# A change to a kernel

A Trainium2 kernel in Tile for eight cores. Each change is traced through the code before it is run; then its result is given, and at the end why.

## The kernel

This version passes the check below. Parts that the changes do not touch are left out, as marked.

~~~python
import numpy as np
from concourse import mybir, bass
from concourse.masks import make_identity
from concourse.replica_groups import get_cc_xor_peer_info
F32 = mybir.dt.float32
I32 = mybir.dt.int32
BF = mybir.dt.bfloat16
OP = mybir.AluOpType
AF = mybir.ActivationFunctionType
AX = mybir.AxisListType
ALL = [list(range(8))]
CORES = ("core_a", "core_b", "hbm")
MAGIC = 12582912.0
LIMIT = 79
TWO_PI = float(2 * np.pi)
TAGS = {"txn": "a2a_s", "kabs": "sin_", "slowl": "gin1", "slow": "u4", "ptC0": "u0", "ptA0": "u2", "ptB1": "u1", "ptC1": "u4", "gj0": "wqn", "gj1": "wqn", "gj2": "wqn", "gr0": "xsq", "ktm": "dwt", "xin": "rcx",  "gr1": "rope",
        "tokscr": "wall", "vt": "gin1", "q6": "g1", "gin0": "wqx", "gin1": "gin1", "gin2": "wqx", "gq0": "u2", "gq1": "ptC2", "gq2": "u0", "s1n": "h2b", "s2n": "res", "cpt": "attn"}
def input_shard_spec():
    return {
        "x": (None, CORES, None, None),
        "txt": (CORES, None, None),
        "L0_tok_log_dt": (CORES,),
        "L0_tok_B_ri": (CORES, None, None),
        "L0_tok_inv_A_real": (CORES, None),
        "L0_tok_A_imag": (CORES, None),
        "L0_ffn_w1": (CORES, None),
        "L0_ffn_w2": (None, CORES),
    }
def rope_tables():
    d = np.arange(16)
    theta = (1.0 / 10000.0 ** (2.0 * (np.arange(8, dtype=np.float32)) / 16)).astype(np.float32)
    m = np.arange(320, dtype=np.float32)[None, :] * theta[d // 2][:, None]
    c, s = np.cos(m), np.sin(m)
    even = (d % 2 == 0)[:, None]
    spm = np.where(even, -s, s)
    s2 = np.where(even, s, -s)
    tq = np.tile(np.concatenate([c, s2]), (4, 1))
    k1 = np.tile(np.concatenate([c, c]), (4, 1))
    k2 = np.tile(np.concatenate([spm, s2]), (4, 1))
    return np.ascontiguousarray(np.stack([tq, k1, k2], 1).astype(np.float32))
def slow_tables():
    t = np.zeros((128, 258), np.float32)
    for g in range(4):
        for d in range(16):
            t[32 * g + d, 32 * g + d] = 1
            t[32 * g + 16 + (d ^ 1), 32 * g + d] = 1
            t[32 * g + d, 128] = 1
        t[32 * g + 16, 129] = 1
    t[:, 130:258] = np.triu(np.full((128, 128), -1e30, np.float32), 1)
    return t
# ... lines 51 to 64 left out
def body(tc, nc, ins, out, sb, psc, pmm, ppv, l_d, rope_d, slow_d):
    V, S, P, T, D = nc.vector, nc.scalar, nc.gpsimd, nc.tensor, nc.sync
    def tile(shape, dt, name):
        return sb.tile(shape, dt, name=name, tag=TAGS.get(name, name))
    def mmt(shape, dt, name="mm"):
        return pmm.tile(shape, dt, name=name, tag="mm")
    def mul(e, o, a, b):
        e.tensor_tensor(o, a, b, OP.mult)
    sin_ = tile([12, 5, 128], BF, "sin_")
    bri = tile([12, 256], BF, "bri")
    ldt = tile([12, 2], BF, "ldt")
    xin = tile([96, 256], BF, "xin")
    lrow = tile([128, 32], F32, "lrow")
    wqn = tile([128, 4, 512], BF, "wqn")
    wkn = tile([128, 4, 128], BF, "wkn")
    wvn = tile([128, 4, 128], BF, "wvn")
    won = tile([128, 4, 512], BF, "won")
    txt = tile([128, 512], BF, "txt")
    rope = tile([128, 3, 320], F32, "rope")
    w1n = tile([128, 2, 512], BF, "w1n")
    w2n = tile([128, 4, 256], BF, "w2n")
    b1r = tile([128, 2048], BF, "b1r")
    b2r = tile([128, 512], BF, "b2r")
    D.dma_start(out=sin_[:, 1, :], in_=ins["L0_tok_inv_A_real"].rearrange("(a b) n -> a (b n)", b=2))
    S.dma_start(out=sin_[:, 2, :], in_=ins["L0_tok_A_imag"].rearrange("(a b) n -> a (b n)", b=2))
    D.dma_start(out=ldt[:], in_=ins["L0_tok_log_dt"].rearrange("(a b) -> a b", b=2))
    S.dma_start(out=bri[:], in_=ins["L0_tok_B_ri"].rearrange("(a b) n r -> a (b n r)", b=2))
    D.dma_start(out=lrow[:], in_=l_d[:, :])
    S.dma_start(out=xin[:], in_=ins["x"].rearrange("c (a b) n r -> (c a) (b n r)", b=2))
# ... lines 94 to 103 left out
    csq = tile([128, 1024], BF, "csq")
    csk = tile([128, 640], BF, "csk")
# ... lines 106 to 111 left out
    ones = tile([128, 128], BF, "ones")
# ... lines 113 to 121 left out
    dmy = tile([128, 2], F32, "dmy")
# ... lines 123 to 126 left out
    identf = tile([128, 128], F32, "identf")
    V.tensor_copy(identf[:], ident[:])
    def warm(n):
        w = ppv.tile([128, 2, 512], F32, name="warm", tag="pv")
        for _ in range(n):
            T.matmul(w[:, 0, :].rearrange("p (a b) -> p a b", a=4), ident[:], ones[:, None, :].to_broadcast([128, 4, 128]),
                     start=True, stop=True)
# ... lines 134 to 165 left out
    tsc = tile([128, 8, 32, 12], F32, "tokscr")
# ... lines 167 to 179 left out
    txn = tile([128, 512], BF, "txn")
    trs = tile([128, 2], F32, "trs")
    wqx = tile([128, 4, 2, 4, 4, 2, 16], BF, "wqx")
    S.activation(tsn, tf, AF.Sin, scale=TWO_PI)
    S.activation(tcs, ta, AF.Sin, scale=-TWO_PI, bias=halfpi[:])
# ... lines 185 to 188 left out
    cpt = tile([128, 4, 8, 12], F32, "cpt")
# ... lines 190 to 203 left out
    dwt = tile([128, 2, 16, 12], F32, "dwt")
# ... lines 205 to 208 left out
    vt = tile([128, 4, 8, 8, 12], BF, "vt")
# ... lines 210 to 224 left out
    q6 = tile([128, 4, 8, 8, 12], BF, "q6")
# ... lines 226 to 237 left out
    a2a_s = tile([128, 8, 4, 12, 2], BF, "a2a_s")
# ... lines 239 to 242 left out
    for p12 in range(2):
        P.tensor_copy(wkx[:, :, p12, :, p12, :], wk4)
        wkd = wkx[:, :, p12, :, 1 - p12, :].rearrange("p k g (e t) -> p k g e t", t=2)
        for t in range(2):
            P.tensor_copy(wkd[:, :, :, :, t], wks[:, :, :, :, 1 - t])
    xT = tile([128, 4, 320], BF, "xT")
    xsq = tile([128, 4, 320], BF, "xsq")
    ws = tile([128, 2064], BF, "ws")
    s1n = tile([128, 2, 512], BF, "s1n")
    s2n = tile([128, 4, 256], BF, "s2n")
    wsm = tile([128, 2], F32, "wsm")
    wk2 = wkx[:].rearrange("p k a g u d -> p k (a g u d)")
    wq2 = wqx[:].rearrange("p k j i g u d -> p k j (i g u d)")
    csv = csk[:, 512:640]
    def wprep(src, dst):
        pt = mmt([128, 4, 128], BF, "pt")
        for k in range(4):
            T.transpose(pt[:, k, :], src(k), ident[:])
        S.copy(dst, pt[:])
    def wprep1():
        for hf in range(2):
            wprep(lambda k: s1n[:, hf, k * 128:(k + 1) * 128],
                  ws[:, 0:1024].rearrange("p (k o) -> p k o", k=4)[:, :, hf * 128:(hf + 1) * 128])
    def wprep2():
        for o in range(2):
            wprep(lambda k: s2n[:, k, o * 128:(o + 1) * 128],
                  ws[:, 1024 + o * 512:1024 + (o + 1) * 512].rearrange("p (k o) -> p k o", k=4))
    def colsum(c):
        if c == 0:
            cps = psc.tile([128, 2, 512], F32, name="cps", tag="sc")
            for k in range(4):
                T.matmul(cps[0:1, 0, :], ones[:, 0:1], wk2[:, k, :], start=(k == 0), stop=(k == 3))
                T.matmul(cps[0:1, 1, 0:128], ones[:, 0:1], wvn[:, k, :], start=(k == 0), stop=(k == 3))
            S.mul(csk[0:1, :], cps[0:1].rearrange("p a b -> p (a b)")[:, 0:640], -1.0 / 512)
        else:
            cpq = mmt([128, 512], F32, "cpq")
            for k in range(4):
                T.matmul(cpq[0:1, :], ones[:, 0:1], wqn[:, k, :], start=(k == 0), stop=(k == 3))
            for j in range(2):
                for u in range(2):
                    S.mul(csq[0:1, j * 512:(j + 1) * 512].rearrange("p (i g u d) -> p i g u d", i=4, g=4, u=2)[:, :, :, u, :],
                          cpq[0:1, 256 * j:256 * j + 256].rearrange("p (g i d) -> p i g d", g=4, i=4), -1.0 / 512)
    rcol = tile([128, 3], F32, "rcol")
    rk4 = tile([128, 3], F32, "rk4")
    tq = tile([128, 320], F32, "tq")
    qT = tile([128, 2, 4, 320], BF, "qT")
    kT = tile([128, 2, 320], BF, "kT")
    ktm = tile([128, 2, 320], BF, "ktm")
    ktn = tile([128, 2, 320], BF, "ktn")
    va = tile([128, 2, 8, 17], BF, "va")
    vb = tile([128, 8, 2, 17], BF, "vb")
# ... lines 294 to 296 left out
    P.memset(vb[64:128, :, 1, 16:17], 1.0)
    dgf = tile([128, 3, 128], F32, "dgf")
    def kproj(s0, n):
        s = slice(s0, s0 + n)
        pk = psc.tile([128, 2, 2, 256], F32, name="pk", tag="sc")
        for p12 in range(2):
            for j in range(2):
                for k in range(4):
                    T.matmul(pk[:, p12, j, 0:n], wk2[:, k, p12 * 256 + j * 128:p12 * 256 + j * 128 + 128], xT[:, k, s],
                             start=(k == 0 and j == 0), stop=False, skip_group_check=True)
        return pk
    def qproj(s0, n, j):
        s = slice(s0, s0 + n)
        pq = psc.tile([128, 4, 256], F32, name="pq", tag="sc")
        for i in range(4):
            for k in range(4):
                T.matmul(pq[:, i, 0:n], wq2[:, k, j, i * 128:i * 128 + 128], xT[:, k, s],
                         start=(k == 0 and i % 2 == 0), stop=(k == 3), skip_group_check=True)
        return pq
    def vproj(k0, kn, hf, pr):
        ks = slice(k0, k0 + kn)
        for k in range(4):
            T.matmul(pr[hf:hf + kn, 0:128], xT[:, k, ks], wvn[:, k, :], start=(k == 0), stop=False, skip_group_check=True)
        if k0 < 192:
            T.matmul(pr[hf:hf + kn, 0:128], mrow[:, ks], csv, start=False, stop=True, skip_group_check=True)
    ts_ = slice(192, 320)
    rbs = tile([128, 320], F32, "rbs")
    S.activation(s1n[:], w1n[:], AF.Sign)
    S.activation(s2n[:], w2n[:], AF.Sign)
    tx_ps = mmt([128, 4, 128], BF, "txp")
    for k in range(4):
        T.transpose(tx_ps[:, k, :], txn[:, k * 128:(k + 1) * 128], ident[:])
    S.copy(xT[:, :, ts_], tx_ps[:])
    P.memset(rk4[:, 2:3], 0.25)
    P.memset(rbs[:, ts_], 1.0)
    wprep1()
    for k in range(4):
        for j in range(2):
            S.copy(wqx[:, k, j, :, :, 0, :], wqn[:, k, 256 * j:256 * j + 256].rearrange("p (g i d) -> p i g d", g=4, i=4))
    P.tensor_copy(wqf[:, 0:64, 1, :], wqf[:, 0:64, 0, :])
    P.tensor_copy(wqf[:, 64:128, 1, :], wqf[:, 64:128, 0, :])
    pk_t = kproj(192, 128)
    colsum(1)
    wprep2()
    colsum(0)
    kt_ps = ppv.tile([128, 2, 512], F32, name="kt_ps", tag="pv")
    def ktok(hh):
        for hp in range(6 * hh, 6 * hh + 6):
            for st in range(2):
                vv, qq = ((vre, q6[:, 0]), (vim, q6[:, 2]))[st]
                for be in range(2):
                    for par in range(2):
                        rows = slice(64 * par, 64 * par + 64)
                        qv = qq[rows].rearrange("p (a t) c h -> p a t c h", t=2)[:, :, be, :, hp]
                        T.matmul(kt_ps[64 * be:64 * be + 64, par, hp * 32:hp * 32 + 32].rearrange("p (a c) -> p a c", a=4),
                                 vv[rows, :, hp], qv, start=(st == 0), stop=(st == 1), skip_group_check=True)
        for par in range(2):
            src = kt_ps[:, par, hh * 192:hh * 192 + 192].rearrange("p (h a c) -> p c a h", a=4, c=8)
            dst = a2a_s[:, :, :, 6 * hh:6 * hh + 6, par]
            (V.tensor_copy if par else S.copy)(dst, src)
    ktok(0)
    ktok(1)
    with tc.collective(replica_groups=ALL, shared_outs=[a2a_d[:]], sems=1) as cc:
        (recv,) = cc.sems
        inc = cc.remote_dma_broadcast_einops(a2a_d[:].rearrange("p r a h -> p r (a h)"),
                                             a2a_s[:].rearrange("p s a h t -> p s (a h t)"),
                                             remote_sem=recv, rearrange="R p S f -> S p R f")
        cc.wait_inc(recv, inc, acquire=[a2a_d[:]])
    S.activation(dmy[:, 1:2], dmy[:, 0:1], AF.Exp)
    pqt = []
    for j in range(2):
        pqt.append(qproj(192, 128, j))
    pr_t = mmt([128, 128], F32, "pr")
    vproj(192, 128, 0, pr_t)
    S.copy(va[:, 1, :, 0:16], pr_t[:].rearrange("p (g d) -> p g d", d=16))
    wall = tile([128, 8, 2064], BF, "wall")
    sht = [128, 2, 128]
    V.tensor_tensor(ktm[:, :, ts_], pk_t[:, 0, :, 0:128], rope[:, 1, None, ts_].to_broadcast(sht), OP.mult)
    V.tensor_tensor(ktn[:, :, ts_], pk_t[:, 1, :, 0:128], rope[:, 2, None, ts_].to_broadcast(sht), OP.mult)
    V.tensor_tensor(kT[:, :, ts_], ktm[:, :, ts_], ktn[:, :, ts_], OP.add)
    V.memset(ws[:, 2048:2064], 0.0)
    V.tensor_reduce(wsm[:, 0:1], w1n[:].rearrange("p a b -> p (a b)"), AX.X, OP.add, apply_absolute_value=True)
    V.tensor_reduce(wsm[:, 1:2], w2n[:].rearrange("p a b -> p (a b)"), AX.X, OP.add, apply_absolute_value=True)
    V.tensor_copy(ws[:, 2048:2050], wsm[:])
    V.tensor_tensor(ws[:, 2050:2052], wsm[:], ws[:, 2048:2050], OP.subtract)
    with tc.collective(replica_groups=ALL, shared_outs=[wall[:]], sems=1) as cc:
        (recv,) = cc.sems
        inc = cc.remote_dma_broadcast_einops(wall[:], ws[:], remote_sem=recv, repeat="R p f -> S p R f")
        cc.wait_inc(recv, inc, acquire=[wall[:]])
    qtiles = {"A": (0, 128), "B": (128, 64), "C": (192, 128)}
    causal = {"A": [0], "B": [0, 1], "C": [0, 1, 2]}
    ptiles = {}
    def scores(qt, kt, j):
        q0, qn = qtiles[qt]
        if (qt, kt) not in ptiles:
            if kt == 1:
                ptiles[(qt, kt)] = tile([128, 2, 4, 2, qn], BF, f"pt{qt}1")
            else:
                ptiles[(qt, kt)] = tile([128, 2, 4, 4, qn], BF, f"pt{qt}{kt}")
        pt = ptiles[(qt, kt)]
        n = (2 if kt == 1 else 4) * qn
        sps = [psc.tile([128, 2, 512], F32, name="s", tag="sc") for _ in range(2)]
        for g in range(4):
            rows = slice(32 * g, 32 * g + 32)
            ob = sps[g // 2][:, g % 2, 0:n]
            fl = dict(start=True, stop=True, skip_group_check=True)
            if kt == 1:
                for hf in range(2):
                    o = ob[64 * hf:64 * hf + 64].rearrange("p (i q) -> p i q", i=2)
                    T.matmul(o, kT[rows, j, 128:192], qT[rows, j, 2 * hf:2 * hf + 2, q0:q0 + qn], tile_position=(32 * g, 64 * hf), **fl)
            else:
                k0 = 0 if kt == 0 else 192
                o = ob.rearrange("p (i q) -> p i q", i=4)
                T.matmul(o, kT[rows, j, k0:k0 + 128], qT[rows, j, :, q0:q0 + qn], tile_position=(32 * g, 0), **fl)
        for h in range(2):
            dst = pt[:, j, 2 * h:2 * h + 2]
            S.activation(dst.rearrange("p g i q -> p g (i q)"), sps[h][:, :, 0:n], AF.Exp, scale=rk4[:, kt:kt + 1])
            mask(qt, kt, j, h)
    def mask(qt, kt, j, h):
        qn = qtiles[qt][1]
        pt = ptiles[(qt, kt)]
        if (qt, kt) in (("A", 0), ("C", 2)):
            v = pt[:, j, 2 * h:2 * h + 2].rearrange("p g i q -> p (g i) q")
            P.affine_select(v, v, [[0, 8], [1, qn]], OP.is_ge, 0.0, base=0, channel_multiplier=-1)
        if (qt, kt) == ("B", 1):
            for hf in range(2):
                v = pt[64 * hf:64 * hf + 64, j, 2 * h:2 * h + 2].rearrange("p g i q -> p (g i) q")
                P.affine_select(v, v, [[0, 4], [1, qn]], OP.is_ge, 0.0, base=0, channel_multiplier=-1)
    attn = tile([128, 3, 512], BF, "attn")
    rc = tile([128, 3, 2, 16], F32, "rc")
    pvt = {}
    def pv(qt, qi, j):
        q0, qn = qtiles[qt]
        if j == 0:
            pvt[qt] = ppv.tile([128, 2, 512], F32, name="po", tag="pv")
        po = pvt[qt]
        ks = sorted(causal[qt], key=lambda k: (k == {"A": 0, "B": 1, "C": 9}[qt]))
        first = True
        for kt in ks:
            pt = ptiles[(qt, kt)]
            last = kt == ks[-1]
            for g in range(4):
                for i2 in range(2):
                    c0 = (g * 4 + i2 * 2) * 17
                    end = last and g == 3 and i2 == 1
                    if kt == 1:
                        T.matmul(po[0:qn, j, c0:c0 + 34], pt[:, j, g, i2, :], vb[:, 4 * j + g].rearrange("p a e -> p (a e)"),
                                 start=first, stop=end, skip_group_check=True)
                        first = False
                    else:
                        for hf in range(2):
                            T.matmul(po[0:qn, j, c0 + 17 * hf:c0 + 17 * hf + 17], pt[:, j, g, 2 * hf + i2, :],
                                     va[:, 0 if kt == 0 else 1, 4 * j + g, :], start=first, stop=end and hf == 1, skip_group_check=True)
                            first = False
        pov = po[0:qn, j, 0:272].rearrange("p (h e) -> p h e", e=17)
        V.reciprocal(rc[0:qn, qi, j], pov[:, :, 16])
        for hf in range(2):
            o = attn[0:qn, qi, j * 256:(j + 1) * 256].rearrange("p (g f i d) -> p f g i d", g=4, f=2, i=2)[:, hf]
            pin = pov.rearrange("p (g i f) e -> p f g i e", i=2, f=2)[:, hf, :, :, 0:16]
            rin = rc[0:qn, qi, j].rearrange("p (g i f) -> p f g i", i=2, f=2)[:, hf].unsqueeze(3).to_broadcast([qn, 4, 2, 16])
            V.tensor_tensor(o, pin, rin, OP.mult)
    def slow():
        sl = tile([128, 258], F32, "slow")
        mb = tile([128, 128], BF, "slowm")
        mx = tile([128, 3, 2, 4, 4], F32, "slowx")
        ml = tile([128, 3, 2, 4, 128], BF, "slowl")
        S.dma_start(out=sl[:], in_=slow_d[:, :])
        P.memset(ml[:].rearrange("p a b c d -> p (a b c d)").bitcast(F32), 0.0)
        P.memset(mx[:].rearrange("p a b c d -> p (a b c d)"), 0.0)
        V.tensor_copy(mb[:], sl[:, 0:128])
        V.tensor_tensor(kT[:], kT[:], rbs[:, None, :].to_broadcast([128, 2, 320]), OP.mult)
        P.memset(rk4[:], 0.25)
        for qi, (qt, kend, hb) in enumerate((("A", 128, 4), ("B", 192, 2), ("C", 320, 1))):
            q0, qn = qtiles[qt]
            for j in range(2):
                for h0 in range(0, 16, 2 * hb):
                    ps = psc.tile([128, 2, 512], F32, name="s", tag="sc")
                    pv_ = ps[0:qn, :, 0:hb * kend].rearrange("p b (h k) -> p b h k", k=kend)
                    for h in range(h0, h0 + 2 * hb):
                        g, i = divmod(h, 4)
                        rows = slice(32 * g, 32 * g + 32)
                        T.matmul(pv_[:, (h - h0) // hb, h % hb, :], qT[rows, j, i, q0:q0 + qn], kT[rows, j, 0:kend],
                                 start=(h % hb == 0), stop=(h % hb == hb - 1), tile_position=(32 * g, 0), skip_group_check=True)
                    for b in range(2):
                        dg_ = pv_[:, b, :, kend - qn:kend]
                        V.tensor_tensor(dg_, dg_, sl[0:qn, None, 130:130 + qn].to_broadcast([qn, hb, qn]), OP.add)
                    V.tensor_reduce(mx[0:qn, qi, j].rearrange("p g i -> p (g i)")[:, h0:h0 + 2 * hb].rearrange("p (b h) -> p b h", b=2),
                                    pv_, AX.X, OP.max)
                V.tensor_scalar(ml[:, qi, j].rearrange("p i (g r) -> p g i r", g=4)[:, :, :, 16], mx[:, qi, j], -1.0, None, OP.mult)
        V.tensor_scalar(kT[:], kT[:], sl[:, 128:129], sl[:, 129:130], OP.mult, OP.add)
        for j in range(2):
            for i2 in range(2):
                ps = psc.tile([128, 2, 512], F32, name="s", tag="sc")
                for b in range(2):
                    i = 2 * i2 + b
                    T.matmul(ps[:, b, 0:320], mb[:], qT[:, j, i, :], start=True, stop=False, skip_group_check=True)
                    for qi, (q0, qn) in enumerate(qtiles.values()):
                        T.matmul(ps[:, b, q0:q0 + qn], ml[0:qn, qi, j, i, :], ident[0:qn, 0:qn], start=False, stop=True, skip_group_check=True)
                V.tensor_copy(qT[:, j, 2 * i2:2 * i2 + 2, :], ps[:, :, 0:320])
        for j in range(2):
            scores("C", 2, j)
            scores("A", 0, j)
            scores("C", 0, j)
    tk = slice(0, 192)
    V.tensor_copy(xT[:, :, tk].rearrange("p a (r h) -> p a r h", h=24), a2a_d[:].rearrange("p r a h -> p a r h"))
    V.tensor_tensor(xsq[:, :, tk], xT[:, :, tk], xT[:, :, tk], OP.mult)
    for j in range(2):
        V.tensor_tensor(qT[:, j, :, ts_], pqt[j][:, :, 0:128], rope[:, 0, None, ts_].to_broadcast([128, 4, 128]), OP.mult)
    fm = tile([128, 4], F32, "fm")
    kabs = tile([128, 2, 320], BF, "kabs")
    pk0 = ppv.tile([128, 2, 2, 256], F32, name="pk0", tag="pv")
    for p12 in range(2):
        for j in range(2):
            for k in range(4):
                T.matmul(pk0[:, p12, j, 0:192], wk2[:, k, p12 * 256 + j * 128:p12 * 256 + j * 128 + 128], xT[:, k, tk],
                         start=(k == 0 and j == 0), stop=False, skip_group_check=True)
    st0 = mmt([128, 512], F32, "st")
    for k in range(4):
        T.matmul(st0[0:1, 0:192], ones[:, 0:1], xT[:, k, tk], start=(k == 0), stop=False, skip_group_check=True)
    for ci, (k0, kn, hf) in enumerate([(0, 128, 0), (128, 64, 0), (128, 64, 64)]):
        ks = slice(k0, k0 + kn)
        cc0 = 256 + 2 * min(ci, 1)
        for t, src in enumerate((xT, xsq)):
            for k in range(4):
                T.matmul(st0[hf:hf + kn, cc0 + t:cc0 + t + 1], src[:, k, ks], ones[:, 0:1], start=False, stop=True, skip_group_check=True)
    S.copy(mrow[0:1, tk], st0[0:1, 0:192])
    c4 = tile([128, 2, 2], F32, "c4")
    c5 = tile([128, 2], F32, "c5")
    V.tensor_scalar(c4[:], st0[:, 256:260].rearrange("p (a b) -> p a b", b=2), 1.0 / 512, None, OP.mult)
    V.tensor_tensor(c5[:], c4[:, :, 0], c4[:, :, 0], OP.mult)
    V.scalar_tensor_tensor(c5[:], c4[:, :, 1], 1e-5, c5[:], OP.add, OP.subtract)
    P.tensor_tensor(rcol[:, 0:2], c5[:], mhalf[:], OP.pow)
    S.mul(dgf[:, 0, :], identf[:], rcol[:, 0:1])
    S.mul(dgf[0:64, 1, 0:64], identf[0:64, 0:64], rcol[0:64, 1:2])
    S.mul(rk4[:, 0:2], rcol[:, 0:2], 0.25)
    for p12 in range(2):
        for j in range(2):
            T.matmul(pk0[:, p12, j, 0:192], csk[:, p12 * 256 + j * 128:p12 * 256 + j * 128 + 128], mrow[:, tk],
                     start=False, stop=(j == 1), skip_group_check=True)
    scores("C", 2, 0)
    shk = [128, 2, 192]
    rb0 = mmt([128, 192], F32, "rb")
    T.matmul(rb0[:, 0:128], onef[:], dgf[:, 0, :], start=True, stop=False, skip_group_check=True)
    T.matmul(rb0[:, 128:192], onef[0:64, :], dgf[0:64, 1, 0:64], start=False, stop=True, skip_group_check=True)
    V.tensor_tensor(ktm[:, :, tk], pk0[:, 0, :, 0:192], rope[:, 1, None, tk].to_broadcast(shk), OP.mult)
    V.tensor_tensor(ktn[:, :, tk], pk0[:, 1, :, 0:192], rope[:, 2, None, tk].to_broadcast(shk), OP.mult)
    V.tensor_copy(rbs[:, tk], rb0[:])
    mul(V, tq[:, tk], rope[:, 0, tk], rbs[:, tk])
    V.tensor_tensor(kT[:, :, tk], ktm[:, :, tk], ktn[:, :, tk], OP.add)
    mul(P, kabs[:], kT[:], rbs[:, None, :].to_broadcast([128, 2, 320]))
    def qpiece(j, i2):
        pq = mmt([128, 2, 256], F32, "pq")
        for i in range(2):
            c0 = (2 * i2 + i) * 128
            for k in range(4):
                T.matmul(pq[:, i, 0:192], wq2[:, k, j, c0:c0 + 128], xT[:, k, tk], start=(k == 0 and i == 0), stop=False, skip_group_check=True)
            T.matmul(pq[:, i, 0:192], csq[:, j * 512 + c0:j * 512 + c0 + 128], mrow[:, tk], start=False, stop=(i == 1), skip_group_check=True)
        V.tensor_tensor(qT[:, j, 2 * i2:2 * i2 + 2, tk], pq[:, :, 0:192], tq[:, None, tk].to_broadcast(shk), OP.mult)
    qpiece(0, 0)
    qpiece(0, 1)
    scores("C", 2, 1)
    scores("A", 0, 0)
    qpiece(1, 0)
    qpiece(1, 1)
    scores("A", 0, 1)
    V.tensor_reduce(fm[:, 2:3], kabs[:].rearrange("p a b -> p (a b)"), AX.X, OP.max, apply_absolute_value=True)
    V.tensor_reduce(fm[:, 3:4], qT[:, 1].rearrange("p i q -> p (i q)"), AX.X, OP.max, apply_absolute_value=True)
    V.tensor_reduce(fm[:, 0:1], qT[:, 0].rearrange("p i q -> p (i q)"), AX.X, OP.max, apply_absolute_value=True)
    V.tensor_tensor(fm[:, 1:2], fm[:, 0:1], fm[:, 3:4], OP.max)
    fl_ps = mmt([128, 256], F32, "flp")
    T.matmul(fl_ps[0:1, 0:128], fm[:, 1:2], identf[:], start=True, stop=False, skip_group_check=True)
    T.matmul(fl_ps[0:1, 128:256], fm[:, 2:3], identf[:], start=False, stop=True, skip_group_check=True)
    fr = tile([128, 4], F32, "fr")
    fli = tile([128, 1], I32, "fli")
    V.tensor_reduce(fr[0:1, 0:2], fl_ps[0:1].rearrange("p (a b) -> p a b", a=2), AX.X, OP.max)
    V.tensor_scalar(fr[0:1, 2:3], fr[0:1, 0:1], fr[0:1, 1:2], 8.0, OP.mult, OP.mult)
    V.tensor_scalar(fli[0:1], fr[0:1, 2:3], 1e6, None, OP.min)
    et = mybir.EngineType
    big = nc.values_load(fli[0:1, 0:1], engines=[et.PE, et.Activation, et.DVE, et.Pool, et.SP],
                         skip_runtime_bounds_check_because="only compared with a constant")
    scores("C", 0, 0)
    scores("C", 0, 1)
    pr0 = mmt([128, 128], F32, "pr")
    vproj(0, 128, 0, pr0)
    pr1 = mmt([128, 128], F32, "pr")
    vproj(128, 64, 0, pr1)
    vproj(128, 64, 64, pr1)
    V.tensor_scalar(va[:, 0, :, 0:16], pr0[:].rearrange("p (g d) -> p g d", d=16), rcol[:, 0:1], None, OP.mult)
    for hf in range(2):
        r = slice(64 * hf, 64 * hf + 64)
        V.tensor_scalar(vb[r, :, hf, 0:16], pr1[r].rearrange("p (g d) -> p g d", d=16), rcol[r, 1:2], None, OP.mult)
    with tc.If(big > LIMIT):
        slow()
    order = ["A", "B", "C"]
    wsr = tile([128, 2], F32, "wsr")
    mw = tile([128, 2], F32, "mw_s")
    h2b = tile([128, 3, 512], F32, "h2b")
    res = tile([128, 3, 512], BF, "res")
    st8 = [dict() for _ in range(3)]
    def wo_a(qi):
        n = qtiles[order[qi]][1]
        pa = mmt([128, 4, 128], BF, "pa")
        for k in range(4):
            T.transpose(pa[:, k, 0:n], attn[0:n, qi, k * 128:(k + 1) * 128], ident[0:n, 0:n])
        aT = tile([128, 4, 128], BF, f"aT{qi}")
        V.tensor_copy(aT[:, :, 0:n], pa[:, :, 0:n])
        st8[qi]["aT"] = aT
    def wo_b(qi):
        qt = order[qi]
        q0, n = qtiles[qt]
        d = st8[qi]
        aT = d["aT"]
        ph = mmt([128, 512], F32, "ph")
        if qt == "C":
            T.matmul(ph[0:n, :], ident[:], txt[:], start=True, stop=False, skip_group_check=True)
        else:
            for k in range(4):
                T.matmul(ph[0:n, k * 128:(k + 1) * 128], xT[:, k, q0:q0 + n], ident[:], start=(k == 0), stop=False, skip_group_check=True)
        for k in range(4):
            T.matmul(ph[0:n, :], aT[:, k, 0:n], won[:, k, :], start=False, stop=(k == 3), skip_group_check=True)
        bst = tile([128, 6], F32, f"bst{qi}")
        mv = tile([128, 2], F32, f"mv{qi}")
        V.bn_stats(bst[0:n], ph[0:n, :])
        V.bn_aggr(mv[0:n], bst[0:n])
        sc_ = tile([128, 20], F32, f"scal{qi}")
        scb = tile([128, 4], BF, f"scalb{qi}")
        d.update(n=n, sc=sc_, scb=scb, c=lambda i: sc_[0:n, i:i + 1], b=lambda i: scb[0:n, i:i + 1])
        col, bcol = d["c"], d["b"]
        P.tensor_scalar(col(1), mv[0:n, 1:2], 512.0 * (1 + 1e-6), 512.0 * 1e-11, OP.mult, OP.add)
        P.tensor_tensor(col(2), col(1), mhalf[0:n, 0:1], OP.pow)
        xcb = tile([128, 512], BF, f"xcb{qi}")
        V.tensor_scalar(xcb[0:n], ph[0:n, :], mv[0:n, 0:1], None, OP.subtract)
        V.tensor_tensor(h2b[0:n, qi, :], ph[0:n, :], b2r[0:n, :], OP.add)
        V.tensor_reduce(col(3), xcb[0:n], AX.X, OP.max, apply_absolute_value=True)
        V.tensor_scalar(col(4), col(3), col(2), 1e-5, OP.mult, OP.max)
        V.reciprocal(col(5), col(4))
        V.tensor_scalar(bcol(0), col(5), col(2), 127.0, OP.mult, OP.mult)
        dg = tile([128, 128], BF, f"dg{qi}")
        V.tensor_scalar(dg[0:n, 0:n], ident[0:n, 0:n], bcol(0), None, OP.mult)
        d["dg1"], d["xcb"] = dg, xcb
    def wo_c(qi):
        d = st8[qi]
        n, col, bcol = d["n"], d["c"], d["b"]
        px = mmt([128, 4, 128], F32, "px")
        for k in range(4):
            T.matmul(px[:, k, 0:n], d["xcb"][0:n, k * 128:(k + 1) * 128], d["dg1"][0:n, 0:n], start=(k == 0), stop=(k == 3), skip_group_check=True)
        xq = tile([128, 4, 128], BF, f"xq{qi}")
        V.tensor_scalar(xq[:, :, 0:n], px[:, :, 0:n], MAGIC, MAGIC, OP.add, OP.subtract)
        d["xq"] = xq
        V.reciprocal(col(6), bcol(0))
        V.tensor_scalar(col(7), col(6), col(2), mw[0:n, 0:1], OP.mult, OP.mult)
        d["gin"] = tile([128, 2048], F32, f"gin{qi}")
        d["g"] = tile([128, 2048], BF, f"g{qi}")
        d["gq"] = tile([128, 16, 128], BF, f"gq{qi}")
    def ffn1(qi, c):
        d = st8[qi]
        n, col = d["n"], d["c"]
        pf = mmt([128, 512], F32, "pf")
        for k in range(4):
            T.matmul(pf[0:n].rearrange("p (a b) -> p a b", a=2), d["xq"][:, k, 0:n],
                     wall[:, 2 * c:2 * c + 2, k * 256:(k + 1) * 256], start=(k == 0), stop=(k == 3))
        cs = slice(c * 512, (c + 1) * 512)
        V.scalar_tensor_tensor(d["gin"][0:n, cs], pf[0:n], col(7), b1r[0:n, cs], OP.mult, OP.add)
    def gelu(qi, c2):
        d = st8[qi]
        n, col = d["n"], d["c"]
        cs = slice(c2 * 1024, (c2 + 1) * 1024)
        S.activation(d["g"][0:n, cs], d["gin"][0:n, cs], AF.Gelu)
        V.tensor_reduce(col(9 + c2), d["g"][0:n, cs], AX.X, OP.max, apply_absolute_value=True)
    def quant2(qi):
        d = st8[qi]
        n, col, bcol = d["n"], d["c"], d["b"]
        V.tensor_tensor(col(11), col(9), col(10), OP.max)
        V.tensor_scalar(col(12), col(11), float(1e-5 * np.sqrt(2048.0) * 1e-3), 1.0 / 127, OP.max, OP.mult)
        V.reciprocal(col(18), col(12))
        V.tensor_copy(bcol(1), col(18))
        dg = tile([128, 128], BF, f"dgg{qi}")
        V.tensor_scalar(dg[0:n, 0:n], ident[0:n, 0:n], bcol(1), None, OP.mult)
        d["dg"] = dg
    def sumsq(qi):
        d = st8[qi]
        n, col, bcol = d["n"], d["c"], d["b"]
        gj = tile([128, 2048], BF, f"gj{qi}")
        S.activation(gj[0:n], d["g"][0:n], AF.Square, accum_out=col(13))
        P.tensor_scalar(col(14), col(13), 1.0, 2048.0 * 1e-6, OP.mult, OP.add)
        P.tensor_tensor(col(15), col(14), mhalf[0:n, 0:1], OP.pow)
        V.reciprocal(col(16), bcol(1))
        V.tensor_scalar(col(17), col(16), col(15), mw[0:n, 1:2], OP.mult, OP.mult)
    def gquant(qi, c, pool=False):
        d = st8[qi]
        n = d["n"]
        pg = psc.tile([128, 2, 512], F32, name="pg", tag="sc")[:, 0, :].rearrange("p (a b) -> p a b", a=4)
        for k in range(4):
            T.matmul(pg[:, k, 0:n], d["g"][0:n, (4 * c + k) * 128:(4 * c + k + 1) * 128], d["dg"][0:n, 0:n],
                     start=(k == 0), stop=(k == 3), skip_group_check=True)
        dst = d["gq"][:, 4 * c:4 * c + 4, 0:n]
        if pool:
            gr = tile([128, 4, 128], F32, f"gr{c % 2}")
            S.activation(gr[:, :, 0:n], pg[:, :, 0:n], AF.Identity, bias=magic[:])
            P.tensor_scalar(dst, gr[:, :, 0:n], -MAGIC, 1.0, OP.add, OP.mult)
        else:
            V.tensor_scalar(dst, pg[:, :, 0:n], MAGIC, MAGIC, OP.add, OP.subtract)
    def ffn2(qi):
        d = st8[qi]
        n, col = d["n"], d["c"]
        py = ppv.tile([128, 2, 512], F32, name="py", tag="pv")
        for o in range(16):
            T.matmul(py[0:n, 0, :], d["gq"][:, o, 0:n], wall[:, o // 2, 1024 + (o % 2) * 512:1024 + (o % 2) * 512 + 512],
                     start=(o == 0), stop=(o == 15))
        V.scalar_tensor_tensor(res[0:n, qi, :], py[0:n, 0, :], col(17), h2b[0:n, qi, :], OP.mult, OP.add)
    scores("B", 0, 0)
    pv("A", 0, 0)
    pv("A", 0, 1)
    scores("B", 0, 1)
    wo_a(0)
    scores("B", 1, 0)
    scores("B", 1, 1)
    wo_b(0)
    scores("C", 1, 0)
    pv("B", 1, 0)
    pv("B", 1, 1)
    scores("C", 1, 1)
    V.tensor_reduce(wsr[:], wall[:, :, 2048:2052].rearrange("p r (u t) -> p t r u", t=2), AX.XY, OP.add)
    mw_ps = mmt([128, 2], F32, "mw")
    T.matmul(mw_ps[:], onef[:], wsr[:], start=True, stop=True)
    V.tensor_scalar(mw[:], mw_ps[:], 1.0 / (2048 * 512), None, OP.mult)
    wo_a(1)
    wo_c(0)
    ffn1(0, 0)
    wo_b(1)
    ffn1(0, 1)
    ffn1(0, 2)
    pv("C", 2, 0)
    pv("C", 2, 1)
    ffn1(0, 3)
    S.activation(dmy[:, 1:2], dmy[:, 0:1], AF.Gelu)
    wo_a(2)
    gelu(0, 0)
    gelu(0, 1)
    wo_c(1)
    quant2(0)
    sumsq(0)
    ffn1(1, 0)
    wo_b(2)
    ffn1(1, 1)
    ffn1(1, 2)
    ffn1(1, 3)
    for c in range(4):
        gquant(0, c, c % 2 == 1)
    gelu(1, 0)
    wo_c(2)
    ffn2(0)
    gelu(1, 1)
    quant2(1)
    ffn1(2, 0)
    ffn1(2, 1)
    for c in range(4):
        gquant(1, c, c % 2 == 1)
    gelu(2, 0)
    ffn1(2, 2)
    ffn1(2, 3)
    gelu(2, 1)
    sumsq(1)
    quant2(2)
    ffn2(1)
    with tc.collective(replica_groups=ALL, shared_outs=[gath[:]], sems=3) as cc:
        recvs = cc.sems
        def send(qi):
            n = qtiles[order[qi]][1]
            for arm in tc.SwitchCoreId(engines=[mybir.EngineType.Pool], n=128):
                r = arm.logical % 8
                if r:
                    pi = get_cc_xor_peer_info(arm.logical, r)
                    cc.remote_dma(gath[0:n, r - 1, qi], res[0:n, qi], remote_sem=recvs[qi], pid=pi.peer_pid,
                                  routing_id=pi.peer_routing_id, dma_engine_mask=pi.peer_dma_mask)
                else:
                    if qi == 0:
                        cc.wait_entry_barrier(synchronizes=[gath[:]])
                    cnt = sum(bin(get_cc_xor_peer_info(arm.logical, q).peer_dma_mask).count("1") for q in range(1, 8))
                    cc.wait_inc(recvs[qi], cnt, acquire=[gath[0:n, :, qi]])
        def store(qi):
            q0, n = qtiles[order[qi]]
            D.dma_start(out=out[0, q0:q0 + n, :], in_=res[0:n, qi, :])
            D.dma_start(out=out[1:8, q0:q0 + n, :].rearrange("c s f -> s c f"), in_=gath[0:n, :, qi, :])
        send(0)
        store(0)
        for c in range(4):
            gquant(2, c, c % 2 == 1)
        send(1)
        store(1)
        sumsq(2)
        ffn2(2)
        send(2)
        store(2)
~~~

## The check

Each version is built for the chip and then run in the instruction-level simulator with its race detector on. The run must end, and the outputs must be finite and agree with the reference within bounds. A version can fail by a data race, a semaphore race, a deadlock, NaN or inf, wrong values, a read of memory that it has not written, or a refusal by the build. The simulator fills memory that was never written with NaN and refuses most reads of bytes that still belong to an earlier tile. Tile gives a tile its slot at its first write; tiles of one tag take their slots in the order in which the code first writes them, while other ready work may be reordered; a deadlock over slots is found when the kernel is built.

## Change 1, to the kernel above

~~~diff
--- before.py
+++ after.py
@@ -14,7 +14,7 @@
 LIMIT = 79
 TWO_PI = float(2 * np.pi)
 TAGS = {"txn": "a2a_s", "kabs": "sin_", "slowl": "gin1", "slow": "u4", "ptC0": "u0", "ptA0": "u2", "ptB1": "u1", "ptC1": "u4", "gj0": "wqn", "gj1": "wqn", "gj2": "wqn", "gr0": "xsq", "ktm": "dwt", "xin": "rcx",  "gr1": "rope",
-        "tokscr": "wall", "vt": "gin1", "q6": "g1", "gin0": "wqx", "gin1": "gin1", "gin2": "wqx", "gq0": "u2", "gq1": "ptC2", "gq2": "u0", "s1n": "h2b", "s2n": "res", "cpt": "attn"}
+        "tokscr": "wall", "vt": "gin1", "q6": "g1", "gin0": "wqx", "gin2": "gin1", "gin1": "wqx", "gq0": "u2", "gq1": "ptC2", "gq2": "u0", "s1n": "h2b", "s2n": "res", "cpt": "attn"}
 def input_shard_spec():
     return {
         "x": (None, CORES, None, None),
@@ -267,21 +267,12 @@
         for o in range(2):
             wprep(lambda k: s2n[:, k, o * 128:(o + 1) * 128],
                   ws[:, 1024 + o * 512:1024 + (o + 1) * 512].rearrange("p (k o) -> p k o", k=4))
-    def colsum(c):
-        if c == 0:
-            cps = psc.tile([128, 2, 512], F32, name="cps", tag="sc")
-            for k in range(4):
-                T.matmul(cps[0:1, 0, :], ones[:, 0:1], wk2[:, k, :], start=(k == 0), stop=(k == 3))
-                T.matmul(cps[0:1, 1, 0:128], ones[:, 0:1], wvn[:, k, :], start=(k == 0), stop=(k == 3))
-            S.mul(csk[0:1, :], cps[0:1].rearrange("p a b -> p (a b)")[:, 0:640], -1.0 / 512)
-        else:
-            cpq = mmt([128, 512], F32, "cpq")
-            for k in range(4):
-                T.matmul(cpq[0:1, :], ones[:, 0:1], wqn[:, k, :], start=(k == 0), stop=(k == 3))
-            for j in range(2):
-                for u in range(2):
-                    S.mul(csq[0:1, j * 512:(j + 1) * 512].rearrange("p (i g u d) -> p i g u d", i=4, g=4, u=2)[:, :, :, u, :],
-                          cpq[0:1, 256 * j:256 * j + 256].rearrange("p (g i d) -> p i g d", g=4, i=4), -1.0 / 512)
+    def colsum():
+        cps = psc.tile([128, 2, 512], F32, name="cps", tag="sc")
+        for k in range(4):
+            T.matmul(cps[0:1, 0, :], ones[:, 0:1], wk2[:, k, :], start=(k == 0), stop=(k == 3))
+            T.matmul(cps[0:1, 1, 0:128], ones[:, 0:1], wvn[:, k, :], start=(k == 0), stop=(k == 3))
+        S.mul(csk[0:1, :], cps[0:1].rearrange("p a b -> p (a b)")[:, 0:640], -1.0 / 512)
     rcol = tile([128, 3], F32, "rcol")
     rk4 = tile([128, 3], F32, "rk4")
     tq = tile([128, 320], F32, "tq")
@@ -323,22 +314,27 @@
     rbs = tile([128, 320], F32, "rbs")
     S.activation(s1n[:], w1n[:], AF.Sign)
     S.activation(s2n[:], w2n[:], AF.Sign)
+    cpq = mmt([128, 512], F32, "cpq")
+    for k in range(4):
+        T.matmul(cpq[0:1, :], ones[:, 0:1], wqn[:, k, :], start=(k == 0), stop=(k == 3))
     tx_ps = mmt([128, 4, 128], BF, "txp")
     for k in range(4):
         T.transpose(tx_ps[:, k, :], txn[:, k * 128:(k + 1) * 128], ident[:])
+    for j in range(2):
+        for u in range(2):
+            S.mul(csq[0:1, j * 512:(j + 1) * 512].rearrange("p (i g u d) -> p i g u d", i=4, g=4, u=2)[:, :, :, u, :],
+                  cpq[0:1, 256 * j:256 * j + 256].rearrange("p (g i d) -> p i g d", g=4, i=4), -1.0 / 512)
     S.copy(xT[:, :, ts_], tx_ps[:])
     P.memset(rk4[:, 2:3], 0.25)
     P.memset(rbs[:, ts_], 1.0)
     wprep1()
+    wprep2()
     for k in range(4):
         for j in range(2):
             S.copy(wqx[:, k, j, :, :, 0, :], wqn[:, k, 256 * j:256 * j + 256].rearrange("p (g i d) -> p i g d", g=4, i=4))
     P.tensor_copy(wqf[:, 0:64, 1, :], wqf[:, 0:64, 0, :])
     P.tensor_copy(wqf[:, 64:128, 1, :], wqf[:, 64:128, 0, :])
     pk_t = kproj(192, 128)
-    colsum(1)
-    wprep2()
-    colsum(0)
     kt_ps = ppv.tile([128, 2, 512], F32, name="kt_ps", tag="pv")
     def ktok(hh):
         for hp in range(6 * hh, 6 * hh + 6):
@@ -363,20 +359,20 @@
                                              remote_sem=recv, rearrange="R p S f -> S p R f")
         cc.wait_inc(recv, inc, acquire=[a2a_d[:]])
     S.activation(dmy[:, 1:2], dmy[:, 0:1], AF.Exp)
-    pqt = []
-    for j in range(2):
-        pqt.append(qproj(192, 128, j))
+    S.activation(s1n[:], w1n[:], AF.Abs, accum_out=wsm[:, 0:1])
+    S.activation(s2n[:], w2n[:], AF.Abs, accum_out=wsm[:, 1:2])
+    pqt = [qproj(192, 128, 0)]
+    V.tensor_tensor(ktm[:, :, ts_], pk_t[:, 0, :, 0:128], rope[:, 1, None, ts_].to_broadcast([128, 2, 128]), OP.mult)
+    V.tensor_tensor(ktn[:, :, ts_], pk_t[:, 1, :, 0:128], rope[:, 2, None, ts_].to_broadcast([128, 2, 128]), OP.mult)
+    V.tensor_tensor(qT[:, 0, :, ts_], pqt[0][:, :, 0:128], rope[:, 0, None, ts_].to_broadcast([128, 4, 128]), OP.mult)
+    colsum()
+    pqt.append(qproj(192, 128, 1))
     pr_t = mmt([128, 128], F32, "pr")
     vproj(192, 128, 0, pr_t)
     S.copy(va[:, 1, :, 0:16], pr_t[:].rearrange("p (g d) -> p g d", d=16))
     wall = tile([128, 8, 2064], BF, "wall")
-    sht = [128, 2, 128]
-    V.tensor_tensor(ktm[:, :, ts_], pk_t[:, 0, :, 0:128], rope[:, 1, None, ts_].to_broadcast(sht), OP.mult)
-    V.tensor_tensor(ktn[:, :, ts_], pk_t[:, 1, :, 0:128], rope[:, 2, None, ts_].to_broadcast(sht), OP.mult)
     V.tensor_tensor(kT[:, :, ts_], ktm[:, :, ts_], ktn[:, :, ts_], OP.add)
     V.memset(ws[:, 2048:2064], 0.0)
-    V.tensor_reduce(wsm[:, 0:1], w1n[:].rearrange("p a b -> p (a b)"), AX.X, OP.add, apply_absolute_value=True)
-    V.tensor_reduce(wsm[:, 1:2], w2n[:].rearrange("p a b -> p (a b)"), AX.X, OP.add, apply_absolute_value=True)
     V.tensor_copy(ws[:, 2048:2050], wsm[:])
     V.tensor_tensor(ws[:, 2050:2052], wsm[:], ws[:, 2048:2050], OP.subtract)
     with tc.collective(replica_groups=ALL, shared_outs=[wall[:]], sems=1) as cc:
@@ -497,26 +493,20 @@
             scores("C", 2, j)
             scores("A", 0, j)
             scores("C", 0, j)
+            scores("C", 1, j)
     tk = slice(0, 192)
     V.tensor_copy(xT[:, :, tk].rearrange("p a (r h) -> p a r h", h=24), a2a_d[:].rearrange("p r a h -> p a r h"))
     V.tensor_tensor(xsq[:, :, tk], xT[:, :, tk], xT[:, :, tk], OP.mult)
-    for j in range(2):
-        V.tensor_tensor(qT[:, j, :, ts_], pqt[j][:, :, 0:128], rope[:, 0, None, ts_].to_broadcast([128, 4, 128]), OP.mult)
+    V.tensor_tensor(qT[:, 1, :, ts_], pqt[1][:, :, 0:128], rope[:, 0, None, ts_].to_broadcast([128, 4, 128]), OP.mult)
     fm = tile([128, 4], F32, "fm")
     kabs = tile([128, 2, 320], BF, "kabs")
-    pk0 = ppv.tile([128, 2, 2, 256], F32, name="pk0", tag="pv")
-    for p12 in range(2):
-        for j in range(2):
-            for k in range(4):
-                T.matmul(pk0[:, p12, j, 0:192], wk2[:, k, p12 * 256 + j * 128:p12 * 256 + j * 128 + 128], xT[:, k, tk],
-                         start=(k == 0 and j == 0), stop=False, skip_group_check=True)
     st0 = mmt([128, 512], F32, "st")
     for k in range(4):
         T.matmul(st0[0:1, 0:192], ones[:, 0:1], xT[:, k, tk], start=(k == 0), stop=False, skip_group_check=True)
-    for ci, (k0, kn, hf) in enumerate([(0, 128, 0), (128, 64, 0), (128, 64, 64)]):
-        ks = slice(k0, k0 + kn)
-        cc0 = 256 + 2 * min(ci, 1)
-        for t, src in enumerate((xT, xsq)):
+    for t, src in enumerate((xT, xsq)):
+        for ci, (k0, kn, hf) in enumerate([(0, 128, 0), (128, 64, 0), (128, 64, 64)]):
+            ks = slice(k0, k0 + kn)
+            cc0 = 256 + 2 * min(ci, 1)
             for k in range(4):
                 T.matmul(st0[hf:hf + kn, cc0 + t:cc0 + t + 1], src[:, k, ks], ones[:, 0:1], start=False, stop=True, skip_group_check=True)
     S.copy(mrow[0:1, tk], st0[0:1, 0:192])
@@ -526,22 +516,26 @@
     V.tensor_tensor(c5[:], c4[:, :, 0], c4[:, :, 0], OP.mult)
     V.scalar_tensor_tensor(c5[:], c4[:, :, 1], 1e-5, c5[:], OP.add, OP.subtract)
     P.tensor_tensor(rcol[:, 0:2], c5[:], mhalf[:], OP.pow)
-    S.mul(dgf[:, 0, :], identf[:], rcol[:, 0:1])
-    S.mul(dgf[0:64, 1, 0:64], identf[0:64, 0:64], rcol[0:64, 1:2])
-    S.mul(rk4[:, 0:2], rcol[:, 0:2], 0.25)
+    V.tensor_scalar(dgf[:, 0, :], identf[:], rcol[:, 0:1], None, OP.mult)
+    V.tensor_scalar(dgf[0:64, 1, 0:64], identf[0:64, 0:64], rcol[0:64, 1:2], None, OP.mult)
+    P.tensor_scalar(rk4[:, 0:2], rcol[:, 0:2], 0.25, None, OP.mult)
+    pk0 = ppv.tile([128, 2, 2, 256], F32, name="pk0", tag="pv")
     for p12 in range(2):
         for j in range(2):
+            for k in range(4):
+                T.matmul(pk0[:, p12, j, 0:192], wk2[:, k, p12 * 256 + j * 128:p12 * 256 + j * 128 + 128], xT[:, k, tk],
+                         start=(k == 0 and j == 0), stop=False, skip_group_check=True)
             T.matmul(pk0[:, p12, j, 0:192], csk[:, p12 * 256 + j * 128:p12 * 256 + j * 128 + 128], mrow[:, tk],
                      start=False, stop=(j == 1), skip_group_check=True)
-    scores("C", 2, 0)
     shk = [128, 2, 192]
     rb0 = mmt([128, 192], F32, "rb")
     T.matmul(rb0[:, 0:128], onef[:], dgf[:, 0, :], start=True, stop=False, skip_group_check=True)
     T.matmul(rb0[:, 128:192], onef[0:64, :], dgf[0:64, 1, 0:64], start=False, stop=True, skip_group_check=True)
+    scores("C", 2, 0)
+    V.tensor_copy(rbs[:, tk], rb0[:])
+    mul(V, tq[:, tk], rope[:, 0, tk], rbs[:, tk])
     V.tensor_tensor(ktm[:, :, tk], pk0[:, 0, :, 0:192], rope[:, 1, None, tk].to_broadcast(shk), OP.mult)
     V.tensor_tensor(ktn[:, :, tk], pk0[:, 1, :, 0:192], rope[:, 2, None, tk].to_broadcast(shk), OP.mult)
-    V.tensor_copy(rbs[:, tk], rb0[:])
-    mul(V, tq[:, tk], rope[:, 0, tk], rbs[:, tk])
     V.tensor_tensor(kT[:, :, tk], ktm[:, :, tk], ktn[:, :, tk], OP.add)
     mul(P, kabs[:], kT[:], rbs[:, None, :].to_broadcast([128, 2, 320]))
     def qpiece(j, i2):
@@ -555,27 +549,21 @@
     qpiece(0, 0)
     qpiece(0, 1)
     scores("C", 2, 1)
-    scores("A", 0, 0)
     qpiece(1, 0)
     qpiece(1, 1)
+    scores("A", 0, 0)
     scores("A", 0, 1)
     V.tensor_reduce(fm[:, 2:3], kabs[:].rearrange("p a b -> p (a b)"), AX.X, OP.max, apply_absolute_value=True)
     V.tensor_reduce(fm[:, 3:4], qT[:, 1].rearrange("p i q -> p (i q)"), AX.X, OP.max, apply_absolute_value=True)
     V.tensor_reduce(fm[:, 0:1], qT[:, 0].rearrange("p i q -> p (i q)"), AX.X, OP.max, apply_absolute_value=True)
     V.tensor_tensor(fm[:, 1:2], fm[:, 0:1], fm[:, 3:4], OP.max)
     fl_ps = mmt([128, 256], F32, "flp")
+    scores("C", 0, 0)
+    scores("C", 0, 1)
     T.matmul(fl_ps[0:1, 0:128], fm[:, 1:2], identf[:], start=True, stop=False, skip_group_check=True)
     T.matmul(fl_ps[0:1, 128:256], fm[:, 2:3], identf[:], start=False, stop=True, skip_group_check=True)
-    fr = tile([128, 4], F32, "fr")
-    fli = tile([128, 1], I32, "fli")
-    V.tensor_reduce(fr[0:1, 0:2], fl_ps[0:1].rearrange("p (a b) -> p a b", a=2), AX.X, OP.max)
-    V.tensor_scalar(fr[0:1, 2:3], fr[0:1, 0:1], fr[0:1, 1:2], 8.0, OP.mult, OP.mult)
-    V.tensor_scalar(fli[0:1], fr[0:1, 2:3], 1e6, None, OP.min)
-    et = mybir.EngineType
-    big = nc.values_load(fli[0:1, 0:1], engines=[et.PE, et.Activation, et.DVE, et.Pool, et.SP],
-                         skip_runtime_bounds_check_because="only compared with a constant")
-    scores("C", 0, 0)
-    scores("C", 0, 1)
+    scores("C", 1, 0)
+    scores("C", 1, 1)
     pr0 = mmt([128, 128], F32, "pr")
     vproj(0, 128, 0, pr0)
     pr1 = mmt([128, 128], F32, "pr")
@@ -585,6 +573,14 @@
     for hf in range(2):
         r = slice(64 * hf, 64 * hf + 64)
         V.tensor_scalar(vb[r, :, hf, 0:16], pr1[r].rearrange("p (g d) -> p g d", d=16), rcol[r, 1:2], None, OP.mult)
+    fr = tile([128, 4], F32, "fr")
+    fli = tile([128, 1], I32, "fli")
+    V.tensor_reduce(fr[0:1, 0:2], fl_ps[0:1].rearrange("p (a b) -> p a b", a=2), AX.X, OP.max)
+    V.tensor_scalar(fr[0:1, 2:3], fr[0:1, 0:1], fr[0:1, 1:2], 8.0, OP.mult, OP.mult)
+    V.tensor_scalar(fli[0:1], fr[0:1, 2:3], 1e6, None, OP.min)
+    et = mybir.EngineType
+    big = nc.values_load(fli[0:1, 0:1], engines=[et.PE, et.Activation, et.DVE, et.Pool, et.SP],
+                         skip_runtime_bounds_check_because="only compared with a constant")
     with tc.If(big > LIMIT):
         slow()
     order = ["A", "B", "C"]
@@ -626,7 +622,8 @@
         P.tensor_tensor(col(2), col(1), mhalf[0:n, 0:1], OP.pow)
         xcb = tile([128, 512], BF, f"xcb{qi}")
         V.tensor_scalar(xcb[0:n], ph[0:n, :], mv[0:n, 0:1], None, OP.subtract)
-        V.tensor_tensor(h2b[0:n, qi, :], ph[0:n, :], b2r[0:n, :], OP.add)
+        S.copy(h2b[0:n, qi, :], ph[0:n, :])
+        P.tensor_tensor(h2b[0:n, qi, :], h2b[0:n, qi, :], b2r[0:n, :], OP.add)
         V.tensor_reduce(col(3), xcb[0:n], AX.X, OP.max, apply_absolute_value=True)
         V.tensor_scalar(col(4), col(3), col(2), 1e-5, OP.mult, OP.max)
         V.reciprocal(col(5), col(4))
@@ -648,15 +645,18 @@
         d["gin"] = tile([128, 2048], F32, f"gin{qi}")
         d["g"] = tile([128, 2048], BF, f"g{qi}")
         d["gq"] = tile([128, 16, 128], BF, f"gq{qi}")
-    def ffn1(qi, c):
+    def ffn1(qi, c2):
         d = st8[qi]
         n, col = d["n"], d["c"]
-        pf = mmt([128, 512], F32, "pf")
-        for k in range(4):
-            T.matmul(pf[0:n].rearrange("p (a b) -> p a b", a=2), d["xq"][:, k, 0:n],
-                     wall[:, 2 * c:2 * c + 2, k * 256:(k + 1) * 256], start=(k == 0), stop=(k == 3))
-        cs = slice(c * 512, (c + 1) * 512)
-        V.scalar_tensor_tensor(d["gin"][0:n, cs], pf[0:n], col(7), b1r[0:n, cs], OP.mult, OP.add)
+        pf = psc.tile([128, 2, 512], F32, name="pf", tag="sc")
+        for h in range(2):
+            c = 2 * c2 + h
+            for k in range(4):
+                T.matmul(pf[0:n, h].rearrange("p (a b) -> p a b", a=2), d["xq"][:, k, 0:n],
+                         wall[:, 2 * c:2 * c + 2, k * 256:(k + 1) * 256], start=(k == 0), stop=(k == 3))
+        for h in range(2):
+            cs = slice(c2 * 1024 + h * 512, c2 * 1024 + h * 512 + 512)
+            V.scalar_tensor_tensor(d["gin"][0:n, cs], pf[0:n, h], col(7), b1r[0:n, cs], OP.mult, OP.add)
     def gelu(qi, c2):
         d = st8[qi]
         n, col = d["n"], d["c"]
@@ -685,7 +685,7 @@
     def gquant(qi, c, pool=False):
         d = st8[qi]
         n = d["n"]
-        pg = psc.tile([128, 2, 512], F32, name="pg", tag="sc")[:, 0, :].rearrange("p (a b) -> p a b", a=4)
+        pg = mmt([128, 4, 128], F32, "pg")
         for k in range(4):
             T.matmul(pg[:, k, 0:n], d["g"][0:n, (4 * c + k) * 128:(4 * c + k + 1) * 128], d["dg"][0:n, 0:n],
                      start=(k == 0), stop=(k == 3), skip_group_check=True)
@@ -712,53 +712,50 @@
     scores("B", 1, 0)
     scores("B", 1, 1)
     wo_b(0)
-    scores("C", 1, 0)
-    pv("B", 1, 0)
-    pv("B", 1, 1)
-    scores("C", 1, 1)
+    S.activation(dmy[:, 1:2], dmy[:, 0:1], AF.Gelu)
+    pv("C", 2, 0)
+    pv("C", 2, 1)
     V.tensor_reduce(wsr[:], wall[:, :, 2048:2052].rearrange("p r (u t) -> p t r u", t=2), AX.XY, OP.add)
     mw_ps = mmt([128, 2], F32, "mw")
     T.matmul(mw_ps[:], onef[:], wsr[:], start=True, stop=True)
     V.tensor_scalar(mw[:], mw_ps[:], 1.0 / (2048 * 512), None, OP.mult)
-    wo_a(1)
+    wo_a(2)
+    pv("B", 1, 0)
+    pv("B", 1, 1)
     wo_c(0)
     ffn1(0, 0)
+    wo_b(2)
+    ffn1(0, 1)
+    wo_a(1)
+    gelu(0, 0)
+    wo_c(2)
+    gelu(0, 1)
     wo_b(1)
-    ffn1(0, 1)
-    ffn1(0, 2)
-    pv("C", 2, 0)
-    pv("C", 2, 1)
-    ffn1(0, 3)
-    S.activation(dmy[:, 1:2], dmy[:, 0:1], AF.Gelu)
-    wo_a(2)
-    gelu(0, 0)
-    gelu(0, 1)
-    wo_c(1)
+    ffn1(2, 0)
     quant2(0)
     sumsq(0)
+    gquant(0, 0)
+    gquant(0, 1, True)
+    gquant(0, 2)
+    gquant(0, 3, True)
+    ffn1(2, 1)
+    gelu(2, 0)
+    wo_c(1)
+    gelu(2, 1)
+    ffn2(0)
+    quant2(2)
+    sumsq(2)
     ffn1(1, 0)
-    wo_b(2)
+    gquant(2, 0)
+    gquant(2, 1, True)
+    gquant(2, 2)
+    gquant(2, 3, True)
     ffn1(1, 1)
-    ffn1(1, 2)
-    ffn1(1, 3)
-    for c in range(4):
-        gquant(0, c, c % 2 == 1)
     gelu(1, 0)
-    wo_c(2)
-    ffn2(0)
     gelu(1, 1)
     quant2(1)
-    ffn1(2, 0)
-    ffn1(2, 1)
-    for c in range(4):
-        gquant(1, c, c % 2 == 1)
-    gelu(2, 0)
-    ffn1(2, 2)
-    ffn1(2, 3)
-    gelu(2, 1)
+    ffn2(2)
     sumsq(1)
-    quant2(2)
-    ffn2(1)
     with tc.collective(replica_groups=ALL, shared_outs=[gath[:]], sems=3) as cc:
         recvs = cc.sems
         def send(qi):
@@ -781,10 +778,9 @@
         send(0)
         store(0)
         for c in range(4):
-            gquant(2, c, c % 2 == 1)
+            gquant(1, c, c % 2 == 1)
+        send(2)
+        store(2)
+        ffn2(1)
         send(1)
         store(1)
-        sumsq(2)
-        ffn2(2)
-        send(2)
-        store(2)
~~~

### Trace

1. Hunks in order.
   - TAGS: `gin2` moves to tag `gin1`, and `gin1` to tag `wqx`.
   - `colsum()` keeps only the `cps` half (PSUM tag `sc`); `cpq` (tag `mm`) moves up beside `tx_ps`, and its `csq` writes follow the transposes.
   - `wprep2()` moves to just after `wprep1()`.
   - Text projections: `wsm` now comes from two `AF.Abs` activations with `accum_out`, overwriting `s1n` and `s2n`; `ktm`, `ktn` and `qT[:, 0]` move earlier; `colsum()` sits between the two `qproj` calls.
   - `slow()` gains `scores("C", 1, j)`.
   - Statistics: `pk0` matmuls move down, the `t` and `ci` loops swap, `dgf` goes to VectorE and `rk4` to GpSimd.
   - `rb0`, `rbs` and `tq` are reordered around `scores("C", 2, 0)`.
   - `scores("A", 0, 0)` moves after `qpiece(1, 1)`; `scores("C", 0, ·)` moves up; `scores("C", 1, ·)` now precedes `tc.If`; the flag load follows the `vb` writes.
   - `h2b` is a ScalarE copy plus a GpSimd add.
   - `ffn1` takes two banks of `sc`; `gquant` takes `mm`.
   - The tail runs query tiles in the order 0, 2, 1, and so do the sends.

2. TAGS. Can two live tiles now meet in `wqx`? `wqx` is last read by `qpiece(1, 1)` through `wq2`. `gin0` is first written in `ffn1(0, 0)` and last read in `gelu(0, 1)`; `gin1` is first written in `ffn1(1, 0)`, which comes later in the code. Tag `gin1` holds `vt`, then `slowl`, then `gin2`; `slowl` is last read by the matmuls inside `slow()`. The sequence has no backward edge, so it closes.

3. `cpq` and `csq`. `cpq[0:1, :]` is 512 fp32, which is 2048 bytes or one bank. Its four matmuls have `start` at k = 0 and `stop` at k = 3. The `csq` writes read it for j, u = 0, 0 to 1, 1 and reach `csq[0:1, 0:1024]` before `qpiece` reads `csq`. The next `mm` tile, `txp`, has reads that do not depend on `cpq`'s readers in a circle. Closed.

4. `wprep2` and `wsm`. `wprep(lambda k: s2n...)` reads Sign results before the `AF.Abs` writes `s2n`, in code order, so Tile's tracked write-after-read edge holds the Abs back. `accum_out=wsm[:, 0:1]` and `wsm[:, 1:2]` supply both columns before `V.tensor_copy(ws[:, 2048:2050], wsm[:])`. The Trainium skill says the accumulator output adds the fp32 results along the free dimension, so the sum of absolute values keeps its meaning.

5. The `sc` slots in the text part. First writes run `pk`, `pq` (j = 0), `cps`, `pq` (j = 1). `pk_t` is read by the `ktm` and `ktn` multiplies, which precede `colsum()`. `pqt[0]` is read by the `qT[:, 0]` multiply, also before the second `qproj`. `pqt[1]` is read after the `a2a_d` wait and before the first `scores`. Each slot's readers stand before the next demand for it, so no circle exists here.

6. Statistics. The `st0` loop swap leaves the same six groups in columns 256 to 259; only the first row-sum matmuls carry `start` for k = 0 as before, and the others have `start=False`. Does the first group's clearing reach partitions 32 to 127? It writes `st0[0:1]`, so by the Trainium skill's PSUM page the cleared region is quadrant 0 only. The swap does not alter which matmul is first in each quadrant and column: t = 0 and t = 1 use distinct columns, and `ci` = 1 and 2 use distinct quadrants. The swap therefore does not change the arithmetic. `rcol` and `rk4` are SBUF, so `P.tensor_scalar(rk4...)` is legal for GpSimd.

7. The moved `scores("C", 1, ·)`. It reads `kT[rows, j, 128:192]` and `qT[..., 192:320]`, both written earlier. It creates `ptiles[("C", 1)]` with `tile([128, 2, 4, 2, qn], BF, "ptC1")`: 2·4·2·128·2 = 4096 bytes per partition. TAGS gives `"ptC1": "u4"`. The first write is now the Exp activation of j = 0, ahead of `tc.If(big > LIMIT)`.

8. Who else wants `u4`? `slow()` opens with `sl = tile([128, 258], F32, "slow")`, and TAGS gives `"slow": "u4"`, a line the diff leaves alone. Its first write is `S.dma_start(out=sl[:], in_=slow_d[:, :])`. Before the change the order in `u4` was `slow`, then `ptC1` at `scores("C", 1, 0)` after the If. Now it is `ptC1`, then `slow`.

9. Can `ptC1` be released before that DMA? Its release depends on all of its accessors. `pv("C", 2, j)` reads it for `kt == 1`, after the If. The new line `scores("C", 1, j)` inside `slow()` also writes it, since `(qt, kt) not in ptiles` is false and the same tile is reused. That write comes after `sl` is used: `V.tensor_copy(mb[:], sl[:, 0:128])` feeds the `ps` matmuls, and `V.tensor_scalar(kT[:], kT[:], sl[:, 128:129], ...)` feeds `kT`, which the new scores read. So `sl` needs the slot, the slot needs `ptC1`'s last access, and that access needs `sl`.

10. Does a second slot in `u4` break the circle? The pool creation is in the left-out lines. The printed tiles suggest one slot per tag: `wall` takes 8·2064·2 = 33024 bytes, `wqx` 8192, `tokscr` shares with `wall`, tags `gin1`, `u0`, `u2` and `ptC2` hold 8192 each, and `g1`, `wqn`, `won` and `b1r` hold 4096 or more each. The careful sharing of names, `gin0` on `wqx` for instance, serves one slot. The circle exists regardless of whether `big > LIMIT` holds at run time, because both branches are built.

11. Remaining places. `S.copy(h2b[0:n, qi, :], ph[0:n, :])` reads PSUM on ScalarE, then GpSimd adds SBUF operands only; the operands are legal. `ffn1` for c2 = 0 and 1 covers `gin` columns 0 to 1023 and 1024 to 2047, one bank per matmul. `gquant`'s `pg` is 4·128 fp32, one bank. `gq2` follows `ptC0` in `u0`, whose last read is `pv("C", 2, 1)`; `gq1` follows `ptC2` likewise. The sends use `recvs[qi]` by query tile, and `wait_entry_barrier` stays with `qi == 0`, which is still first.

12. Forecast. The tail, the statistics and the new operands yield no fault. The slot circle in `u4` stands on every schedule: `ptC1` is live across the If while `slow` wants its slot, and the last writer of `ptC1` inside the If needs `slow`'s data. A build with one slot for this tag should find a deadlock. The residual doubt is the unseen slot count.

Verdict before the run: it deadlocks (chance of passing: 4 in 100).

### Result

The version deadlocked.

~~~text
concourse.bass_interp.DeadlockException: Deadlock detected!
Tile slow_782 (needed by I-786, InstDMACopy from kernel.py::459) is waiting for a slot of tag 'u4' of pool 'sb' (bufs=1); all of that tag's slots are held by ptC1_724.
If the tiles on a line above must be live at the same time, raise bufs= for their tag or give some of them another tag.
Core 0, ins I-789, InstTensorCopy from kernel.py::462 deadlocked waiting for instruction I-786, InstDMACopy from kernel.py::459 to complete in instruction I-789
Core 0, ins I-790, InstTensorTensor from kernel.py::463 deadlocked waiting for instruction I-789, InstTensorCopy from kernel.py::462 to start in instruction I-790
Core 0, ins I-793, InstMatmult from kernel.py::474 deadlocked waiting for instruction I-790, InstTensorTensor from kernel.py::463 to complete in instruction I-793
Core 0, ins I-794, InstMatmult from kernel.py::474 deadlocked waiting for instruction I-790, InstTensorTensor from kernel.py::463 to complete in instruction I-794
Core 0, ins I-794, InstMatmult from kernel.py::474 deadlocked waiting for instruction I-793, InstMatmult from kernel.py::474 to start in instruction I-794
Core 0, ins I-795, InstMatmult from kernel.py::474 deadlocked waiting for instruction I-793, InstMatmult from kernel.py::474 to start in instruction I-795
Core 0, ins I-796, InstMatmult from kernel.py::474 deadlocked waiting for instruction I-794, InstMatmult from
~~~

## Trying a fix

Steps 8 and 9 name the circle. The message confirms it: `slow_782`, needed by I-786, the load at line 459, waits for `u4`, held by `ptC1_724`. Its `bufs=1` settles step 10's doubt. `slow` needs a tag whose holders finish before the If.

~~~diff
--- before.py
+++ after.py
@@ -14,5 +14,5 @@
 LIMIT = 79
 TWO_PI = float(2 * np.pi)
-TAGS = {"txn": "a2a_s", "kabs": "sin_", "slowl": "gin1", "slow": "u4", "ptC0": "u0", "ptA0": "u2", "ptB1": "u1", "ptC1": "u4", "gj0": "wqn", "gj1": "wqn", "gj2": "wqn", "gr0": "xsq", "ktm": "dwt", "xin": "rcx",  "gr1": "rope",
+TAGS = {"txn": "a2a_s", "kabs": "sin_", "slowl": "gin1", "slow": "dwt", "ptC0": "u0", "ptA0": "u2", "ptB1": "u1", "ptC1": "u4", "gj0": "wqn", "gj1": "wqn", "gj2": "wqn", "gr0": "xsq", "ktm": "dwt", "xin": "rcx",  "gr1": "rope",
         "tokscr": "wall", "vt": "gin1", "q6": "g1", "gin0": "wqx", "gin2": "gin1", "gin1": "wqx", "gq0": "u2", "gq1": "ptC2", "gq2": "u0", "s1n": "h2b", "s2n": "res", "cpt": "attn"}
 def input_shard_spec():
~~~

`slow` now follows `ktm` in `dwt`. The last printed reader of `ktm` is the `kT[:, :, tk]` add, ahead of the If, and no later printed tile takes that tag. `dwt` already spans 2·16·12·4 = 1536 bytes and `slow` needs 258·4 = 1032, so no space is added. `ptC1` keeps `u4` across the If. The remaining risk is a second fault behind the deadlock, in the reordered tail or the new GpSimd operations. Chance of passing: 84 in 100.

The patched version passed the check.

The run confirms that the build now finds an order and that the outputs pass. The patched version was not run on a chip. The patch cures the fault, keeps every moved line of the change, and adds only the wait for the last use of `ktm`, which stands before the If. One run tested the hunks together, so none is proven alone, and it does not show whether the branch with `slow()` was taken.

## Why change 1 failed

The rule that decides the case is that a tile gets its slot at its first write and gives it up only after all its accessors. With one slot in a tag, two tiles pass only if every use of the first can end before the second is first written. It comes from how Tile allocates slots.

In the first kernel `slow` and `ptC1` met it: `slow` lived only inside the If, and `ptC1` was first written after it.

On a chip. The build stops while the instructions are being ordered, so no program exists and nothing reaches a chip.

The trace in hindsight. The forecast was right. Steps 7 to 9 decided it and hold. Step 10 inferred one slot per tag because the pool creation is left out, and the message settles that for `u4`. Step 5 likewise could not see the slot count of tag `sc`; the patched version passed, so no slot circle stood there or in the reordered tail.

To carry over. When a tile's first write is moved ahead of a conditional block, look for tiles first written inside the block that share its single-slot tag. The moved tile's last use must be able to end before such a tile's first write; a use after the block that depends on the block's work never can.
